# A change to a kernel

A Trainium2 kernel in raw Bass. Each change is traced through the code before it is run; then its result is given, and at the end why.

## The inputs

From the reference program:

~~~python
kernel_name = 'mk_gnn_ffn_d2_gnn_r8_9b8a14'
~~~

The reference program's inputs, by name, type and shape:

~~~text
x: float32 [1250, 512]
src: int32 [40000]
dst: int32 [40000]
L0_gnn_Ws_self: float32 [3, 512, 512]
L0_gnn_Ws_neigh: float32 [3, 512, 512]
L0_gnn_bs: float32 [3, 512]
L0_ffn_gate_w: float32 [16, 512]
L0_ffn_expert_bias: float32 [16]
L0_ffn_shared_gate_up: float32 [1024, 512]
L0_ffn_shared_down: float32 [512, 512]
L0_ffn_expert_gate_up: float32 [16, 1024, 512]
L0_ffn_expert_down: float32 [16, 512, 512]
L1_gnn_norm1_g: float32 [512]
L1_gnn_norm1_b: float32 [512]
L1_gnn_norm2_g: float32 [512]
L1_gnn_norm2_b: float32 [512]
L1_gnn_W_conv: float32 [512, 512]
L1_gnn_b_conv: float32 [512]
L1_gnn_Wq: float32 [512, 512]
L1_gnn_Wk: float32 [512, 512]
L1_gnn_Wv: float32 [512, 512]
L1_gnn_Wo: float32 [512, 512]
L1_gnn_proj: float32 [256, 64]
L1_ffn_input_patterns: float32 [256, 512]
L1_ffn_process_input_weights: float32 [1024, 256]
L1_ffn_process_values: float32 [1024, 256]
L1_ffn_output_input_weights: float32 [256, 256]
L1_ffn_output_patterns: float32 [256, 512]
~~~

## The kernel

This version passes the check below. Parts that the changes do not touch are left out, as marked.

~~~python
from contextlib import ExitStack
import concourse.bass as bass
import concourse.mybir as mybir
F32 = mybir.dt.float32
BF16 = mybir.dt.bfloat16
FP16 = mybir.dt.float16
I32 = mybir.dt.int32
U32 = mybir.dt.uint32
ALU = mybir.AluOpType
ACT = mybir.ActivationFunctionType
AX = mybir.AxisListType
N_TOK, D = 1250, 512
TP = 125
NT = N_TOK // TP
KD = D // 128
# ... lines 16 to 19 left out
RUNS = ECH // RUN
WIN = 40
KEYS = NT * WIN
PASSES = -(-N_TOK // WIN)
# ... lines 24 to 28 left out
NORM_EPS = 1e-5
# ... lines 30 to 37 stand in the diff
K_EPS = 1e-6
# ... lines 39 to 46 left out
    def up(self):
        self.n += 1
        return 1
def build(nc, a):
    with ExitStack() as ctx:
        def sb(name, shape, dt=F32):
            return ctx.enter_context(nc.sbuf_tensor("sb_" + name, shape, dt))[:]
        def sem(name):
            return ctx.enter_context(nc.semaphore(name))
# ... lines 56 to 59 left out
        adj_halves = a_reg[0:TP].bitcast(BF16).rearrange("p (s n h) -> p s n h", s=NT, h=2)
# ... lines 61 to 72 stand in the diff
        inv_deg = sb("inv_deg", [TP, NT])
# ... lines 74 to 92 left out
        slot_i = sb("slot_i", [TP, TOP_K, NT], I32)
        list_i = sb("list_i", [TP, NT, TOP_K], I32)
        tok_id = sb("tok_id", [TP, NT], I32)
# ... lines 96 to 111 stand in the diff
        dst_i = z_reg[0:TP, ECH:2 * ECH].bitcast(I32)
        tile_i = z_reg[0:TP, 2 * ECH:3 * ECH].bitcast(I32)
# ... lines 114 to 125 left out
        first_dst, base = (w_conv_flat[0:TP, 1600 + n * RUNS:1600 + (n + 1) * RUNS] for n in range(2))
# ... lines 127 to 137 left out
        self_sum = blk[0:TP, 1536:2560].rearrange("p (l d) -> p l d", d=D)
        gnn_parts = z_hi_mid + [htok_flat[:, 5 * D:].bitcast(BF16).rearrange("p (t n) -> p t n", n=D)]
# ... lines 140 to 148 stand in the diff
            return v.rearrange("p (t n) -> p t n", t=NT)
        aff, score, hot, prod = (by_tile(small(n)) for n in (0, 1, 2, 3))
        ones_hot = [by_tile(small(4 + k)) for k in range(TOP_K)]
        exp_iota, rank = by_tile(small(7)), by_tile(small(8))
        top8 = small(9)[:, 0:8 * NT].rearrange("p (t n) -> p t n", t=NT)
        top8_i = small(10)[:, 0:8 * NT].bitcast(U32).rearrange("p (t n) -> p t n", t=NT)
        top8_f = small(11)[:, 0:8 * NT].rearrange("p (t n) -> p t n", t=NT)
# ... lines 156 to 165 stand in the diff
        hid = blk[:, 1024:1536]
# ... lines 167 to 179 stand in the diff
        rows3 = blk[0:TP, 0:1536].rearrange("p (m d) -> p m d", d=D)
        attn = blk[:, 1536:2560].rearrange("p (t d) -> p t d", d=D)
# ... lines 182 to 235 left out
        bad_i = blk[0:1, 400:400 + NT].bitcast(I32)
# ... lines 237 to 244 stand in the diff
        list_zeroed, outs_filled, list_scattered = (sem(n) for n in ("list_zeroed", "outs_filled", "list_scattered"))
        ld_take = [sem(f"ld_take{r}") for r in range(NT)]
        out_stored = sem("out_stored")
        v_own, s_own, g_own = (sem(n) for n in ("vector_own", "scalar_own", "pool_own"))
# ... lines 249 to 255 left out
        deg_mm, deg_in, deg_turned, self_in, bias_added = (
            sem(n) for n in ("deg_mm", "deg_in", "deg_turned", "self_in", "bias_added"))
        ln_moments, ln_std, ln_out = (sem(n) for n in ("ln_moments", "ln_std", "ln_out"))
        turned, hT_in = sem("turned"), sem("hT_in")
        z_mm, z_hi, z_diff, z_mid, z_lo = (sem(n) for n in ("z_mm", "z_hi", "z_diff", "z_mid", "z_lo"))
# ... lines 261 to 278 stand in the diff
        DIAG_MM, KM_MM, KMAX_TURNED, K_BIAS_MM = 1, 9, 10, 11
        MEAN_W, HALF, V_ONES, DIAG, KM_READ, K_MAX8, K_DIAG, K_BIAS = 1, 4, 5, 6, 14, 15, 17, 19
        head_pe, head_vec, head_act = (sem("head_" + n) for n in ("pe", "vec", "act"))
# ... lines 282 to 340 left out
        v, s_, g_ = Count(), Count(), Count()
# ... lines 342 to 347 left out
        def turn_of(e, turn):
            return e.bass.s_assert_within(
                turn, 0, PASSES - 1,
                skip_runtime_bounds_check_because="there are PASSES turns at most")
        def run_of(e, run):
# ... lines 353 to 362 stand in the diff
            e.dma_start(x_res[0:112], x_dram[0:112]).then_inc(ld_x, 16)
            e.dma_start(x_res[112:TP], x_dram[112:TP]).then_inc(ld_x, 16)
            e.dma_start(blk[0:TP, 0:N_GNN * D], a["L0_gnn_bs"].partition_broadcast(TP)).then_inc(ld_w0, 16)
            e.dma_start(w_flat[:, 0:2 * KD * D], a["w_gnn"][:, 0:2 * KD * D]).then_inc(ld_w0, 16)
            e.dma_start(w_flat[:, 2 * KD * D:], a["w_gnn"][:, 2 * KD * D:]).then_inc(ld_w1, 16)
# ... lines 368 to 414 stand in the diff
            e.dma_start(n1[:, 0, :], a["L1_gnn_norm1_g"]).then_inc(ld_norms, 16)
# ... lines 416 to 431 left out
        def pool_take(e, i):
            for k in range(TOP_K):
                n = i * TOP_K + k
                r = n % NT
                if n >= NT:
                    e.wait_ge(take_added, n - NT + 1)
# ... lines 438 to 449 stand in the diff
            e.affine_select(out=ident, in_=ident, compare_op=ALU.not_equal, fill=1.0, base=0, pattern=[[-1, 128]],
                            channel_multiplier=1).then_inc(edge_pool, 1)
            e.iota(neg_iota, [[-1, TP]], base=0, channel_multiplier=0,
                   allow_small_or_imprecise_dtypes=True).then_inc(edge_pool, 1)
            e.iota(key_iota, [[1, KEYS]], base=0, channel_multiplier=0,
                   allow_small_or_imprecise_dtypes=True).then_inc(edge_pool, 1)
            e.iota(win_iota, [[WIN, PASSES - 1]], base=WIN, channel_multiplier=0,
                   allow_small_or_imprecise_dtypes=True).then_inc(edge_pool, 1)
# ... lines 458 to 466 left out
            e.wait_ge(node_sum, 3 * NT)
# ... lines 468 to 475 stand in the diff
            e.wait_ge(route_pool, TOK_IOTAS)
# ... lines 477 to 482 left out
            e.wait_ge(list_scattered, 16 * NT * TOP_K)
# ... lines 484 to 498 stand in the diff
                pool_take(e, i)
# ... lines 500 to 510 left out
            e.iota(iota16, [[1, 16]], base=0, channel_multiplier=0,
                   allow_small_or_imprecise_dtypes=True).then_inc(iota_ready, 1)
# ... lines 513 to 515 left out
        def act_silu(e, n):
# ... lines 517 to 520 left out
            e.activation(sil[:, n % 2, 0:w], psum[:, 2 + 2 * (n % 3), 0:w], ACT.Silu).then_inc(sil_ready, 1)
# ... lines 522 to 527 stand in the diff
                e.mul(qk[n // 2][:, 2 * (n % 2):2 * (n % 2) + 2, :].rearrange("p f n -> p (f n)"),
# ... lines 529 to 553 left out
        def scalar(e):
# ... lines 555 to 601 left out
                            act_std(e, 1, i)
# ... lines 603 to 610 stand in the diff
                e.copy(logits_t[:, o:o + w], psum[0:N_EXP, c % 2, 0:w]).then_inc(route_act, 1)
            e.wait_ge(route_pe, LOGITS_TURNED)
            e.activation(aff, psum[0:TP, 1, 0:NT * N_EXP].rearrange("p (t n) -> p t n", t=NT),
# ... lines 614 to 637 stand in the diff
# ... lines 638 to 640 left out
            e.wait_ge(experts_over, 1)
# ... lines 642 to 769 left out
        def vec_hidden(e, n):
            o, w, f = shared_steps[n]
            e.wait_ge(sil_ready, n + 1)
# ... lines 773 to 778 stand in the diff
                r = n % NT
                e.wait_ge(ld_take[r], 16 * (n // NT + 1))
                e.wait_ge(take_added, n)
                e.scalar_tensor_tensor(x_res[:, i, :], ring[:, r, :], gating[:, i, k:k + 1], x_res[:, i, :],
                                       ALU.mult, ALU.add).then_inc(take_added, 1)
# ... lines 784 to 887 left out
        def vector(e):
# ... lines 889 to 1071 left out
            e.tensor_tensor(picked, hot, ones_hot[2], ALU.add).then_inc(route_vec, 1)
# ... lines 1073 to 1093 stand in the diff
            e.wait_ge(route_vec, RANK_READ)
            for k in range(TOP_K):
                e.tensor_tensor(prod, ones_hot[k], rank, ALU.mult).then_inc(v_own, v.up())
                e.wait_ge(v_own, v.n)
                e.tensor_reduce(slot_f[:, :, k], prod, AX.X, ALU.add).then_inc(v_own, v.up())
# ... lines 1099 to 1129 stand in the diff
                    vec_normed(e, 2, i, htok[:, i, :])
# ... lines 1131 to 1284 left out
        def pe_shared_up(e, n):
            o, w, f = shared_steps[n]
            bg = 2 + 2 * (n % 3)
            w_gu, _ = expert_views(0)
# ... lines 1289 to 1296 left out
        def pe_turn_rows(e, g):
            e.wait_ge(s_row, g * 16 + 16)
            for k in range(KD):
                ins = e.transpose(psum[:, 0, k * 128:(k + 1) * 128], xg[:, k * 128:(k + 1) * 128], ident)
            ins.then_inc(s_xt, 1)
        def pe_turn_hidden(e, g, h):
            e.wait_ge(s_hid, g * 2 + h + 3)
            if h == 0:
                e.wait_ge(s_he, g * 2 + 2)
            for k in range(2):
# ... lines 1307 to 1314 stand in the diff
                for part in range(2):
                    if h == 1 and part == 1:
                        pe_turn_hidden(e, g, 0)
                    c = part * D_FF + h * HF
# ... lines 1319 to 1325 stand in the diff
                    pe_turn_hidden(e, g, 1)
                    pe_turn_rows(e, g + 1)
                if k % 2 == 0:
# ... lines 1329 to 1334 stand in the diff
                ins = e.matmul(psum[:, b, s * 256:(s + 1) * 256], qk[n][rows, h // 2, s * 128:(s + 1) * 128],
# ... lines 1336 to 1365 left out
        def tensor(e):
# ... lines 1367 to 1462 left out
            for i in range(NT):
# ... lines 1464 to 1470 stand in the diff
            e.wait_ge(route_pool, BEFORE)
# ... lines 1472 to 1475 left out
            group(e, psum[:, 0, 256:256 + N_EXP], [(ones_b, picked[:, j, :]) for j in range(NT)]).then_inc(route_pe, 1)
# ... lines 1477 to 1500 stand in the diff
                    e.wait_ge(hT_in, 4 * NT + DENSE_TILES)
                    e.wait_ge(ld_qkv, 16)
# ... lines 1503 to 1633 left out
        block = ctx.enter_context(nc.Block())
# ... lines 1635 to 1682 left out
~~~

## The check

Each version is built for the chip and then run in the instruction-level simulator with its race detector on. The run must end, and the outputs must be finite and agree with the reference within bounds. A version can fail by a data race, a semaphore race, a deadlock, NaN or inf, wrong values, a read of memory that it has not written, or a refusal by the build. The simulator fills memory that was never written with NaN and refuses most reads of bytes that still belong to an earlier tile.

## Change 1, to the kernel above

~~~diff
--- before.py
+++ after.py
@@ -30,8 +30,14 @@
 N_EXP, TOP_K, D_FF = 16, 3, 512
 HF = D_FF // 2
 SLOTS = 128
-MIN_BLOCKS = -(-N_TOK * TOP_K // SLOTS)
-MAX_BLOCKS = (N_TOK * TOP_K + N_EXP * SLOTS) // SLOTS
+UNIT = 32
+PER_BLOCK = SLOTS // UNIT
+MAX_UNITS = (N_TOK * TOP_K + N_EXP * (UNIT - 1)) // UNIT
+DUMMY = MAX_UNITS
+UNITS = MAX_UNITS + PER_BLOCK
+N_SLOTS = UNITS * UNIT
+FILL_FROM = N_SLOTS - 5 * SLOTS
+N_TURNS = N_EXP + 2
 W_UP = KD * 2 * D_FF
 HEADS, DH, M_FEAT, N_DENSE = 8, 64, 256, 256
 DENSE_TILES = -(-N_DENSE // TP)
@@ -61,12 +67,13 @@
         adj_lo, adj_hi = adj_halves[:, :, :, 0], adj_halves[:, :, :, 1]
         htok = sb("htok", [TP, NT, D])
         htok_flat = htok.rearrange("p t n -> p (t n)")
-        hT = sb("hT", [128, KD, N_TOK])
+        hT_conv = sb("hT_conv", [128, KD * N_TOK + KD * D])
+        hT = hT_conv[:, 0:KD * N_TOK].rearrange("p (k n) -> p k n", k=KD)
+        w_conv = hT_conv[:, KD * N_TOK:].rearrange("p (k n) -> p k n", k=KD)
         z_reg = sb("z_reg", [128, NT * D])
         z_hi_mid = [part.rearrange("p (t n) -> p t n", n=D)
                     for part in (z_reg[0:TP, 0:NT * D // 2].bitcast(BF16), z_reg[0:TP, NT * D // 2:].bitcast(BF16))]
         w_reg = sb("w_reg", [128, 2, 6 * 1024])
-        w_conv = sb("w_conv", [128, KD, D])
         w_conv_flat = w_conv.rearrange("p k n -> p (k n)")
         blk = sb("blk", [128, 3584])
         ident = sb("ident", [128, 128])
@@ -96,16 +103,16 @@
         picked = sb("picked", [TP, NT, N_EXP], BF16)
         before = sb("before", [TP, TP], BF16)
         ones_b = sb("ones_b", [TP, 128], BF16)
-        n_blk_i = sb("n_blk_i", [128, N_EXP + 1], I32)
-        n_blk_f = sb("n_blk_f", [128, N_EXP])
+        n_unit_i = sb("n_unit_i", [128, N_EXP], I32)
+        n_unit_f = sb("n_unit_f", [128, N_EXP])
         base_f = sb("base_f", [128, N_EXP])
         one16 = sb("one16", [128, N_EXP])
         sil = sb("sil", [128, 2, 418])
         n1 = sb("n1", [128, 2, KD])
         psum = ctx.enter_context(nc.psum_tensor("psum", [128, 8, 512], F32))
         rows_dram = nc.dram_tensor("rows", [N_TOK, D], F32).ap()
-        list_dram = nc.dram_tensor("slot_tokens", [MAX_BLOCKS * SLOTS, 1], I32).ap()
-        outs_dram = nc.dram_tensor("slot_outs", [MAX_BLOCKS * SLOTS, D], F32).ap()
+        list_dram = nc.dram_tensor("slot_tokens", [N_SLOTS, 1], I32).ap()
+        outs_dram = nc.dram_tensor("slot_outs", [N_SLOTS, D], F32).ap()
         x_dram = a["x"].rearrange("(t p) d -> p t d", p=TP)
         o_dram = a["out"].rearrange("(t p) d -> t p d", p=TP)
         src_i = z_reg[0:TP, 0:ECH].bitcast(I32)
@@ -140,9 +147,8 @@
         gnn_diff = htok[:, 3:5, :]
         normed = w_conv_flat[0:TP].rearrange("p (r n) -> p r n", r=4)
         rt = blk[0:TP, 16:16 + 2400]
-        zero_list = blk[:, 2600:2600 + MAX_BLOCKS].bitcast(I32)
+        zero_list = blk[:, 2600:2600 + N_SLOTS // 128].bitcast(I32)
         zero_rows = blk[:, 2660:3172]
-        SPARE = MAX_BLOCKS - MIN_BLOCKS
         def small(n, w=N_EXP * NT):
             return rt[:, n * w:(n + 1) * w]
         def by_tile(v):
@@ -156,10 +162,29 @@
         sel_aff = small(12)[:, 0:TOP_K * NT].rearrange("p (t n) -> p t n", t=NT)
         denom = small(12)[:, 40:40 + NT]
         slot_f = small(13)[:, 0:TOP_K * NT].rearrange("p (t n) -> p t n", t=NT)
-        blk_i = small(14)[:, 0:TOP_K * NT].bitcast(I32).rearrange("p (t n) -> p t n", t=NT)
-        blk_f = small(14)[:, 40:40 + TOP_K * NT].rearrange("p (t n) -> p t n", t=NT)
+        unit_i = small(14)[:, 0:TOP_K * NT].bitcast(I32).rearrange("p (t n) -> p t n", t=NT)
+        unit_f = small(14)[:, 40:40 + TOP_K * NT].rearrange("p (t n) -> p t n", t=NT)
         logits_t = htok_flat[0:N_EXP, 0:N_TOK]
         hid_s = z_reg[:, 0:KD * N_TOK].rearrange("p (k n) -> p k n", k=KD)
+        work = htok_flat[0:1, 1536:]
+        vals = work[:, 0:4 * N_EXP].rearrange("p (v n) -> p v n", v=4)
+        NUMBER, WHOLE, REST, FIRST = range(4)
+        kinds = work[:, 64:96].rearrange("p (a n) -> p a n", a=2)
+        kind_scan = work[:, 96:128].rearrange("p (a n) -> p a n", a=2)
+        places = work[:, 128:160].rearrange("p (a n) -> p a n", a=2)
+        at_turn = work[:, 160:160 + 2 * N_TURNS * N_EXP].rearrange("p (t n) -> p t n", n=N_EXP)
+        turn_vals = work[:, 736:736 + 8 * N_TURNS * N_EXP].rearrange("p (t v n) -> p t v n", v=4, n=N_EXP)
+        turn_iota = work[:, 3040:3040 + N_TURNS]
+        whole_i = work[:, 3060:3076].bitcast(I32)
+        pairs_i = work[:, 3076:3077].bitcast(I32)
+        in_pairs, blocks_in, blocks_to, to_need = (work[:, 3080 + n * N_TURNS:3080 + (n + 1) * N_TURNS] for n in range(4))
+        T_A, T_B = 0, N_TURNS
+        T_VALUE, T_BLOCK, T_NEED, T_PAIRS, T_TURNS, T_END = (
+            2 * N_TURNS, 8 * N_TURNS, 9 * N_TURNS, 10 * N_TURNS, 10 * N_TURNS + 1, 10 * N_TURNS + 2)
+        TAB = T_END + 1
+        tab_f = work[:, 3200:3200 + TAB]
+        turns_f = tab_f[:, 0:8 * N_TURNS].rearrange("p (v t) -> p v t", v=4)
+        tab_i = blk[0:1, 3230:3230 + TAB].bitcast(I32)
         shared_steps = [(o, w, f) for o, w in TOK_CHUNKS for f in range(KD)]
         xg = blk[:, 0:512]
         xgT = blk[:, 512:1024].rearrange("p (k n) -> p k n", k=KD)
@@ -167,13 +192,16 @@
         hidT = blk[:, 1536:2048].rearrange("p (k n) -> p k n", k=KD)
         silg = blk[:, 2048:2560].rearrange("p (h n) -> p h n", h=2)
         y_blk = blk[:, 2560:3072]
-        idx_all = blk[:, 3072:3072 + MAX_BLOCKS].bitcast(I32)
-        idx = blk[:, 3172:3173].bitcast(I32)
+        idx_all = blk[:, 3072:3072 + DUMMY + 1].bitcast(I32)
+        idx = blk[:, 3220:3221].bitcast(I32)
+        LAST_SLOT = 2
+        a_slots = (1, 0)
+        def expert_slot(slot):
+            return w_reg[:, slot, :] if slot < LAST_SLOT else hT_conv[:, 0:6 * 1024]
         def expert_views(slot):
-            w = w_reg[:, slot, :]
+            w = expert_slot(slot)
             return (w[:, 0:W_UP].rearrange("p (k n) -> p k n", k=KD),
                     w[:, W_UP:].rearrange("p (k n) -> p k n", k=KD))
-        slot_need = {x: 16 * (x // 2 + 1 + x % 2) for x in range(N_EXP)}
         ring = z_reg[0:TP, :].rearrange("p (r n) -> p r n", n=D)
         w_q, w_k, w_v = (w_reg[:, 1, n * 2048:(n + 1) * 2048].rearrange("p (k n) -> p k n", k=KD) for n in range(3))
         w_o = w_reg[:, 0, 0:2048].rearrange("p (k n) -> p k n", k=KD)
@@ -237,8 +265,9 @@
         ones_col = blk[0:TP, 420:421]
         top_s = blk[0:TP, 424:432]
         ld_edges, ld_x, ld_w0, ld_w1, ld_router = (sem("ld_" + n) for n in ("edges", "x", "w0", "w1", "router"))
-        ld_up = [sem(f"ld_slot{n}_up") for n in range(2)]
-        ld_down = [sem(f"ld_slot{n}_down") for n in range(2)]
+        ld_shared_up, ld_shared_down = (sem("ld_shared_" + n) for n in ("up", "down"))
+        ld_up = [sem(f"ld_slot{n}_up") for n in range(3)]
+        ld_down = [sem(f"ld_slot{n}_down") for n in range(3)]
         ld_wconv, ld_qkv, ld_wo, ld_norms, ld_last, ld_values = (
             sem("ld_" + n) for n in ("wconv", "qkv", "wo", "norms", "last", "values"))
         rows_stored = [sem(f"rows_stored{n}") for n in range(4)]
@@ -261,18 +290,18 @@
         self_mm, neigh_mm, self_added, node_sum, x_gnn = (
             sem(n) for n in ("self_mm", "neigh_mm", "self_added", "node_sum", "x_gnn"))
         route_pool, route_pe, route_act, route_vec = (sem("route_" + n) for n in ("pool", "pe", "act", "vec"))
-        TOK_IOTAS, BEFORE = 2, 4
+        TOK_IOTAS, TURN_IOTA, BEFORE = 2, 3, 5
         LOGITS_TURNED, RANKS = 4, 5
         AFF = 4
-        FILLS, ONES, PICKED, N_BLK, RANK_READ, SLOT, LIST = 2, 4, 5, 6, 7, 10, 11
+        FILLS, ONES, PICKED, RANK_READ, SLOT, LIST, TABLE = 2, 4, 5, 6, 9, 10, 11
         gate_mm, up_mm, sil_ready, hid_s_ready, down_mm, x_shared = (
             sem(n) for n in ("gate_mm", "up_mm", "sil_ready", "hid_s_ready", "down_mm", "x_shared"))
         s_pass, s_idx, s_col, s_row, s_out = (
             sem(n) for n in ("gather_may_go", "idx_in", "idx_column", "rows_in", "block_out"))
         s_xt, s_xe, s_gu, s_sil, s_hid, s_ht, s_he, s_dn, s_y = (sem(n) for n in (
             "x_turned", "x_copied", "gate_up", "silu", "hidden", "hid_turned", "hid_copied", "down", "block_y"))
-        s_exp, stored, experts_over, take_added = (
-            sem(n) for n in ("expert_done", "blocks_stored", "experts_over", "take_added"))
+        slot_free, stored, experts_over, take_added = (
+            sem(n) for n in ("slot_free", "blocks_stored", "experts_over", "take_added"))
         qkv_mm, qk_in, v_in, sq_ready = (sem(n) for n in ("qkv_mm", "qk_in", "v_in", "sq_ready"))
         prep_pe, prep_vec, bn_var, bn_std, xn_ready = (
             sem(n) for n in ("prep_pe", "prep_vec", "bn_var", "bn_std", "xn_ready"))
@@ -353,10 +382,32 @@
             return e.bass.s_assert_within(
                 run, 0, RUNS - 1,
                 skip_runtime_bounds_check_because="the loop ends before RUNS")
-        def block_of(e, g):
+        def unit_of(e, u):
             return e.bass.s_assert_within(
-                g, 0, MAX_BLOCKS - 1,
-                skip_runtime_bounds_check_because="the experts' blocks are at most MAX_BLOCKS in all")
+                u, 0, DUMMY,
+                skip_runtime_bounds_check_because="the experts' units are at most MAX_UNITS in all, and the dummy's")
+        def from_table(e, column, turn, low, high):
+            return e.value_load(tab_i[0:1, bass.ds(turn + column, 1)], min_val=low, max_val=high)
+        def number_of(e, kind, turn):
+            return from_table(e, T_VALUE * NUMBER + kind, turn, 0, N_EXP - 1)
+        def whole_of(e, turn):
+            return from_table(e, T_VALUE * WHOLE + T_A, turn, 1, N_TOK // SLOTS)
+        def rest_of(e, kind, turn):
+            return from_table(e, T_VALUE * REST + kind, turn, 1, PER_BLOCK)
+        def first_of(e, kind, turn):
+            return from_table(e, T_VALUE * FIRST + kind, turn, 0, DUMMY)
+        def block_at(e, turn):
+            return from_table(e, T_BLOCK, turn, 0, N_SLOTS // UNIT + 2 * N_TURNS)
+        def pairs_of(e):
+            return e.value_load(tab_i[0:1, T_PAIRS:T_PAIRS + 1], min_val=1, max_val=N_EXP // 2)
+        def turns_of(e):
+            return (e.value_load(tab_i[0:1, T_TURNS:T_TURNS + 1], min_val=2, max_val=N_EXP),
+                    e.value_load(tab_i[0:1, T_END:T_END + 1], min_val=3, max_val=N_TURNS - 1))
+        def sync_weights(e, x, slot):
+            w = expert_slot(slot)
+            one = a["w_expert"][bass.ds(x, 1)].rearrange("o p n -> (o p) n")
+            e.dma_start(w[:, 0:W_UP], one[:, 0:W_UP]).then_inc(ld_up[slot], 16)
+            e.dma_start(w[:, W_UP:], one[:, W_UP:]).then_inc(ld_down[slot], 16)
         def sync(e):
             e.dma_start(src_i, a["src"]).then_inc(ld_edges, 16)
             e.dma_start(dst_i, a["dst"]).then_inc(ld_edges, 16)
@@ -368,47 +419,40 @@
             e.dma_start(gate_w.rearrange("p k n -> p (k n)"), a["L0_ffn_gate_w"]).then_inc(ld_router, 16)
             e.dma_start(bias16, a["L0_ffn_expert_bias"].partition_broadcast(TP)).then_inc(ld_router, 16)
             e.wait_ge(z_lo, 3 * NT)
-            e.dma_start(w_reg[:, 0, 0:W_UP], a["w_shared"][:, 0:W_UP]).then_inc(ld_up[0], 16)
-            e.dma_start(w_reg[:, 0, W_UP:], a["w_shared"][:, W_UP:]).then_inc(ld_down[0], 16)
+            e.dma_start(w_reg[:, 0, 0:W_UP], a["w_shared"][:, 0:W_UP]).then_inc(ld_shared_up, 16)
+            e.dma_start(w_reg[:, 0, W_UP:], a["w_shared"][:, W_UP:]).then_inc(ld_shared_down, 16)
             for i in range(NT):
                 e.wait_ge(ln_out, NT + i + 1)
                 e.dma_start(rows_dram[tile(i), :], normed[:, i % 4, :]).then_inc(rows_stored[i % 4], 16)
-            e.wait_ge(self_mm, 3 * NT)
-            e.dma_start(w_reg[:, 1, 0:W_UP], a["w_expert"][0][:, 0:W_UP]).then_inc(ld_up[1], 16)
-            e.dma_start(w_reg[:, 1, W_UP:], a["w_expert"][0][:, W_UP:]).then_inc(ld_down[1], 16)
             for n in range(4):
                 e.wait_ge(rows_stored[n], 16 * len(range(n, NT, 4)))
             e.wait_ge(turned, 4 * NT)
-            e.dma_start(w_conv_flat, a["L1_gnn_W_conv"]).then_inc(ld_wconv, 16)
-            e.wait_ge(route_vec, N_BLK)
+            e.wait_ge(route_vec, TABLE)
             e.wait_ge(outs_filled, 16)
             e.sem_inc(s_xt, 1)
             e.sem_inc(s_hid, 2)
             e.sem_inc(s_he, 2)
             e.sem_inc(s_y, 1)
             e.sem_inc(s_out, 16)
-            e.wait_ge(down_mm, NT)
-            done = 0
-            for x in range(N_EXP):
-                if x + 1 < N_EXP:
-                    if x >= 1:
-                        e.wait_ge(s_exp, x)
-                    e.dma_start(w_reg[:, x % 2, 0:W_UP], a["w_expert"][x + 1][:, 0:W_UP]).then_inc(ld_up[x % 2], 16)
-                    e.dma_start(w_reg[:, x % 2, W_UP:], a["w_expert"][x + 1][:, W_UP:]).then_inc(ld_down[x % 2], 16)
-                else:
-                    e.wait_ge(s_exp, x)
-                    e.dma_start(w_reg[:, 1, :], a["w_qkv"]).then_inc(ld_qkv, 16)
-                number = e.value_load(n_blk_i[0:1, x:x + 1], min_val=1, max_val=10)
-                with e.Fori(0, number) as i:
-                    block = done + i
-                    e.wait_ge(s_y, block + 2)
-                    e.dma_start(outs_dram[bass.ds(block_of(e, block) * SLOTS, SLOTS), :], y_blk).then_inc(s_out, 16)
-                done = e.snap(done + number)
-            e.wait_ge(s_out, done * 16 + 16)
-            e.sem_inc(stored, 1)
+            pairs = pairs_of(e)
+            with e.Fori(0, pairs) as pair:
+                for j in range(2):
+                    for kind, slot in ((T_A, a_slots[j]), (T_B, LAST_SLOT)):
+                        x = number_of(e, kind, pair * 2 + j)
+                        free = 2 * j + (2 if kind == T_B else 1)
+                        e.wait_ge(slot_free, pair * 4 + free)
+                        sync_weights(e, x, slot)
+            turns, end = turns_of(e)
+            with e.Fori(turns, end) as turn:
+                x = number_of(e, T_B, turn)
+                free = from_table(e, T_NEED, turn, 4, 3 * N_TURNS)
+                e.wait_ge(slot_free, free)
+                sync_weights(e, x, LAST_SLOT)
+            e.dma_start(w_reg[:, 1, :], a["w_qkv"]).then_inc(ld_qkv, 16)
             e.wait_ge(take_added, TOP_K * DENSE_TILES)
             e.wait_ge(experts_over, 1)
             e.dma_start(w_reg[:, 0, 0:KD * D], a["w_last"][:, 0:KD * D]).then_inc(ld_wo, 16)
+            e.dma_start(w_conv_flat, a["L1_gnn_W_conv"]).then_inc(ld_wconv, 16)
             e.wait_ge(take_added, TOP_K * NT)
             for n, name in enumerate(("L1_gnn_b_conv", "L1_gnn_norm2_g", "L1_gnn_norm2_b")):
                 e.dma_start(rows3[:, n, :], a[name].partition_broadcast(TP)).then_inc(ld_norms, 16)
@@ -438,12 +482,16 @@
                 e.indirect_dma_start(
                     ring[:, r, :], None, outs_dram,
                     bass.IndirectOffsetOnAxis(ap=slot_i[:, k, i:i + 1], axis=0)).then_inc(ld_take[r], 16)
-        def pool_gather(e, g, column):
-            e.tensor_copy(idx, column).then_inc(s_col, 1)
+        def pool_gather(e, g, unit, rows):
+            e.tensor_copy(idx, idx_all[:, bass.ds(unit_of(e, unit), 1)]).then_inc(s_col, 1)
             e.wait_ge(s_col, g + 1)
             e.sem_inc(s_pass, 1)
-            e.indirect_dma_start(xg, None, rows_dram,
-                                 bass.IndirectOffsetOnAxis(ap=idx, axis=0)).then_inc(s_row, 16)
+            e.indirect_dma_start(xg[0:rows], None, rows_dram,
+                                 bass.IndirectOffsetOnAxis(ap=idx[0:rows], axis=0)).then_inc(s_row, 16)
+        def pool_rest(e, kind, turn, g, unit):
+            with e.Fori(0, rest_of(e, kind, turn)) as i:
+                e.wait_ge(s_xt, g + i + 1)
+                pool_gather(e, g + i, unit + i, UNIT)
         def gpsimd(e):
             e.memset(ident, 0.0).then_inc(edge_pool, 1)
             e.wait_ge(edge_pool, 1)
@@ -468,8 +516,10 @@
             e.iota(exp_iota, [[0, NT], [1, N_EXP]], base=0, channel_multiplier=0,
                    allow_small_or_imprecise_dtypes=True).then_inc(route_pool, 1)
             e.iota(tok_id, [[TP, NT]], base=0, channel_multiplier=1).then_inc(route_pool, 1)
+            e.iota(turn_iota, [[1, N_TURNS]], base=1, channel_multiplier=0,
+                   allow_small_or_imprecise_dtypes=True).then_inc(route_pool, 1)
             e.memset(before, 1.0).then_inc(route_pool, 1)
-            e.wait_ge(route_pool, 3)
+            e.wait_ge(route_pool, BEFORE - 1)
             e.affine_select(out=before, in_=before, compare_op=ALU.is_gt, fill=0.0, base=0, pattern=[[1, TP]],
                             channel_multiplier=-1).then_inc(route_pool, 1)
             e.wait_ge(route_vec, LIST)
@@ -484,15 +534,27 @@
             for n in range(4):
                 e.wait_ge(rows_stored[n], 16 * len(range(n, NT, 4)))
             e.wait_ge(outs_filled, 16)
-            total = e.value_load(n_blk_i[0:1, N_EXP:N_EXP + 1], min_val=N_EXP, max_val=MAX_BLOCKS)
-            e.dma_start(idx_all, list_dram.rearrange("(p c) o -> p (c o)", p=128)).then_inc(s_idx, 16)
-            e.wait_ge(s_idx, 16)
-            with e.Fori(0, total) as g:
-                e.wait_ge(s_xt, g + 1)
-                pool_gather(e, g, idx_all[:, bass.ds(block_of(e, g), 1)])
+            e.wait_ge(route_vec, TABLE)
+            for j in range(PER_BLOCK):
+                e.dma_start(idx_all[j * UNIT:(j + 1) * UNIT, :],
+                            list_dram.rearrange("(p c) o -> p (c o)", p=UNIT)[:, j:j + DUMMY + 1]).then_inc(s_idx, 16)
+            turns, end = turns_of(e)
+            e.wait_ge(s_idx, 16 * PER_BLOCK)
+            with e.Fori(0, turns) as turn:
+                g = block_at(e, turn)
+                pool_rest(e, T_B, turn, g, first_of(e, T_B, turn))
+                g = g + rest_of(e, T_B, turn)
+                unit = first_of(e, T_A, turn)
+                whole = whole_of(e, turn)
+                with e.Fori(0, whole) as i:
+                    e.wait_ge(s_xt, g + i + 1)
+                    pool_gather(e, g + i, unit + i * PER_BLOCK, SLOTS)
+                pool_rest(e, T_A, turn, g + whole, unit + whole * PER_BLOCK)
+            with e.Fori(turns, end) as turn:
+                pool_rest(e, T_B, turn, block_at(e, turn), first_of(e, T_B, turn))
+            total = block_at(e, end)
             e.wait_ge(s_xt, total + 1)
-            e.sem_inc(s_pass, 1)
-            pool_gather(e, total, idx_all[:, 0:1])
+            pool_gather(e, total, DUMMY, UNIT)
             e.wait_ge(stored, 1)
             e.wait_ge(down_mm, NT)
             for i in range(NT):
@@ -522,6 +584,29 @@
         def act_copy_rows(e, g):
             e.wait_ge(s_xt, g + 2)
             e.copy(xgT.rearrange("p k n -> p (k n)"), psum[:, 0, :]).then_inc(s_xe, 1)
+        def act_block(e, g, unit):
+            for h in range(2):
+                e.wait_ge(s_gu, g * 2 + h + 1)
+                e.activation(silg[:, h, :], psum[:, 1 + h, 0:HF], ACT.Silu).then_inc(s_sil, 1)
+            act_copy_rows(e, g + 1)
+            e.wait_ge(s_dn, g + 1)
+            e.wait_ge(s_out, g * 16 + 16)
+            e.copy(y_blk, psum[:, 5, :]).then_inc(s_y, 1)
+            e.wait_ge(s_y, g + 2)
+            e.dma_start(outs_dram[bass.ds(unit_of(e, unit) * UNIT, SLOTS), :], y_blk).then_inc(s_out, 16)
+        def act_unit(e, g, unit):
+            e.wait_ge(s_gu, g * 2 + 2)
+            e.activation(silg[:, 0, 0:128], psum[:, 1, 0:128], ACT.Silu).then_inc(s_sil, 2)
+            act_copy_rows(e, g + 1)
+            e.wait_ge(s_dn, g + 1)
+            e.wait_ge(s_out, g * 16 + 16)
+            e.copy(y_blk[:, 0:128], psum[:, 5, 0:128]).then_inc(s_y, 1)
+            e.wait_ge(s_y, g + 2)
+            e.dma_start(outs_dram[bass.ds(unit_of(e, unit) * UNIT, UNIT), :].rearrange("t (c n) -> c t n", c=KD),
+                        y_blk[:, 0:128]).then_inc(s_out, 16)
+        def act_rest(e, kind, turn, g, unit):
+            with e.Fori(0, rest_of(e, kind, turn)) as i:
+                act_unit(e, g + i, unit + i)
         def act_projected(e, n):
             if n < 4:
                 e.wait_ge(qkv_mm, n + 1)
@@ -603,8 +688,8 @@
             e.wait_ge(route_vec, 1)
             e.dma_start(list_dram.rearrange("(p c) o -> p (c o)", p=128), zero_list).then_inc(list_zeroed, 16)
             e.wait_ge(route_vec, 2)
-            e.dma_start(outs_dram[MIN_BLOCKS * SLOTS:, :].rearrange("(b p) d -> p b d", p=SLOTS),
-                        zero_rows.unsqueeze(1).to_broadcast([128, SPARE, D])).then_inc(outs_filled, 16)
+            e.dma_start(outs_dram[FILL_FROM:, :].rearrange("(b p) d -> p b d", p=SLOTS),
+                        zero_rows.unsqueeze(1).to_broadcast([128, (N_SLOTS - FILL_FROM) // SLOTS, D])).then_inc(outs_filled, 16)
             e.wait_ge(x_gnn, NT)
             for c, (o, w) in enumerate(TOK_CHUNKS):
                 e.wait_ge(route_pe, c + 1)
@@ -614,24 +699,26 @@
                          ACT.Sigmoid).then_inc(route_act, 1)
             for n in range(len(shared_steps)):
                 act_silu(e, n)
-            e.wait_ge(route_vec, N_BLK)
+            e.wait_ge(route_vec, TABLE)
             e.wait_ge(down_mm, NT)
             e.wait_ge(x_shared, NT)
             e.wait_ge(outs_filled, 16)
             act_copy_rows(e, 0)
-            done = 0
-            for x in range(N_EXP):
-                number = e.value_load(n_blk_i[0:1, x:x + 1], min_val=1, max_val=10)
-                with e.Fori(0, number) as i:
-                    block = done + i
-                    for h in range(2):
-                        e.wait_ge(s_gu, block * 2 + h + 1)
-                        e.activation(silg[:, h, :], psum[:, 1 + h, 0:HF], ACT.Silu).then_inc(s_sil, 1)
-                    act_copy_rows(e, block + 1)
-                    e.wait_ge(s_dn, block + 1)
-                    e.wait_ge(s_out, block * 16 + 16)
-                    e.copy(y_blk, psum[:, 5, :]).then_inc(s_y, 1)
-                done = e.snap(done + number)
+            turns, end = turns_of(e)
+            with e.Fori(0, turns) as turn:
+                g = block_at(e, turn)
+                act_rest(e, T_B, turn, g, first_of(e, T_B, turn))
+                g = g + rest_of(e, T_B, turn)
+                unit = first_of(e, T_A, turn)
+                whole = whole_of(e, turn)
+                with e.Fori(0, whole) as i:
+                    act_block(e, g + i, unit + i * PER_BLOCK)
+                act_rest(e, T_A, turn, g + whole, unit + whole * PER_BLOCK)
+            with e.Fori(turns, end) as turn:
+                act_rest(e, T_B, turn, block_at(e, turn), first_of(e, T_B, turn))
+            total = block_at(e, end)
+            e.wait_ge(s_out, total * 16 + 16)
+            e.sem_inc(stored, 1)
             for t in range(DENSE_TILES + 4):
                 for i in of_tiles(t, 4, 0, DENSE_TILES):
                     e.wait_ge(turned, 4 * NT + i + 1)
@@ -773,6 +860,82 @@
             e.wait_ge(up_mm, n + 1)
             e.tensor_tensor(hid_s[:, f, o:o + w], sil[:, n % 2, 0:w], psum[:, 3 + 2 * (n % 3), 0:w],
                             ALU.mult).then_inc(hid_s_ready, 1)
+        def vec_turn_values(e):
+            e.tensor_scalar(kinds[:, 0, :], vals[:, WHOLE, :], 1.0, None, ALU.is_ge).then_inc(v_own, v.up())
+            e.scalar_tensor_tensor(vals[:, REST, :], vals[:, WHOLE, :], -float(PER_BLOCK), n_unit_f[0:1], ALU.mult,
+                                   ALU.add).then_inc(v_own, v.up())
+            e.tensor_copy(vals[:, NUMBER, :], exp_iota[0:1, 0, :]).then_inc(v_own, v.up())
+            e.wait_ge(v_own, v.n)
+            e.scalar_tensor_tensor(kinds[:, 1, :], n_unit_f[0:1], 1.0, kinds[:, 0, :], ALU.is_ge,
+                                   ALU.subtract).then_inc(v_own, v.up())
+            e.tensor_tensor_scan(kind_scan[:, 0, :], one16[0:1], kinds[:, 0, :], 0.0, ALU.mult,
+                                 ALU.add).then_inc(v_own, v.up())
+            e.wait_ge(v_own, v.n)
+            e.tensor_tensor_scan(kind_scan[:, 1, :], one16[0:1], kinds[:, 1, :], 0.0, ALU.mult,
+                                 ALU.add).then_inc(v_own, v.up())
+            e.wait_ge(v_own, v.n)
+            e.tensor_tensor(places, kinds, kind_scan, ALU.mult).then_inc(v_own, v.up())
+            e.wait_ge(v_own, v.n)
+            e.wait_ge(route_pool, TURN_IOTA)
+            for n in range(2):
+                e.tensor_tensor(at_turn[:, n * N_TURNS:(n + 1) * N_TURNS, :],
+                                places[:, n:n + 1, :].to_broadcast([1, N_TURNS, N_EXP]),
+                                turn_iota.unsqueeze(2).to_broadcast([1, N_TURNS, N_EXP]),
+                                ALU.is_equal).then_inc(v_own, v.up())
+            e.wait_ge(v_own, v.n)
+            for n in range(4):
+                e.tensor_tensor(turn_vals[:, :, n, :], at_turn, vals[:, n:n + 1, :].to_broadcast([1, 2 * N_TURNS, N_EXP]),
+                                ALU.mult).then_inc(v_own, v.up())
+        def vec_table(e):
+            e.wait_ge(v_own, v.n)
+            e.tensor_reduce(turns_f.rearrange("p v t -> p t v"), turn_vals, AX.X, ALU.add).then_inc(v_own, v.up())
+            e.tensor_scalar(pairs_i, kind_scan[:, 0, N_EXP - 1:], 1.0, None, ALU.add).then_inc(v_own, v.up())
+            e.wait_ge(v_own, v.n)
+            e.tensor_scalar(turns_f[:, WHOLE:REST + 1, :], turns_f[:, WHOLE:REST + 1, :], 1.0, None,
+                            ALU.max).then_inc(v_own, v.up())
+            e.tensor_scalar(turns_f[:, FIRST, :], turns_f[:, FIRST, :], float(DUMMY), None, ALU.add).then_inc(v_own, v.up())
+            e.tensor_single_scalar(pairs_i, pairs_i, 1, ALU.arith_shift_right).then_inc(v_own, v.up())
+            e.wait_ge(v_own, v.n)
+            e.tensor_copy(tab_f[:, T_PAIRS:T_PAIRS + 1], pairs_i).then_inc(v_own, v.up())
+            e.tensor_tensor(blocks_in, turns_f[:, WHOLE, T_A:T_A + N_TURNS], turns_f[:, REST, T_A:T_A + N_TURNS],
+                            ALU.add).then_inc(v_own, v.up())
+            e.wait_ge(v_own, v.n)
+            two = tab_f[:, T_TURNS:T_TURNS + 1]
+            e.tensor_scalar(two, tab_f[:, T_PAIRS:T_PAIRS + 1], 2.0, None, ALU.mult).then_inc(v_own, v.up())
+            e.wait_ge(v_own, v.n)
+            e.scalar_tensor_tensor(tab_f[:, T_END:T_END + 1], two, 1.0, kind_scan[:, 1, N_EXP - 1:], ALU.add,
+                                   ALU.max).then_inc(v_own, v.up())
+            e.tensor_scalar(in_pairs, turn_iota, two, None, ALU.is_le).then_inc(v_own, v.up())
+            e.tensor_scalar(to_need, turn_iota, two, 2.0, ALU.add, ALU.add).then_inc(v_own, v.up())
+            e.wait_ge(v_own, v.n)
+            e.tensor_tensor(blocks_in, blocks_in, in_pairs, ALU.mult).then_inc(v_own, v.up())
+            e.scalar_tensor_tensor(tab_f[:, T_NEED:T_NEED + N_TURNS], turn_iota, 2.0, to_need, ALU.mult,
+                                   ALU.min).then_inc(v_own, v.up())
+            e.wait_ge(v_own, v.n)
+            e.tensor_tensor(blocks_in, blocks_in, turns_f[:, REST, T_B:T_B + N_TURNS], ALU.add).then_inc(v_own, v.up())
+            e.memset(in_pairs, 1.0).then_inc(v_own, v.up())
+            e.wait_ge(v_own, v.n)
+            e.tensor_tensor_scan(blocks_to, in_pairs, blocks_in, 0.0, ALU.mult, ALU.add).then_inc(v_own, v.up())
+            e.wait_ge(v_own, v.n)
+            e.tensor_tensor(tab_f[:, T_BLOCK:T_BLOCK + N_TURNS], blocks_to, blocks_in, ALU.subtract).then_inc(v_own, v.up())
+            e.wait_ge(v_own, v.n)
+            e.tensor_copy(tab_i, tab_f).then_inc(route_vec, 1)
+        def vec_block(e, g):
+            for h in range(2):
+                e.wait_ge(s_sil, g * 2 + h + 1)
+                e.tensor_tensor(hid[:, h * HF:(h + 1) * HF], silg[:, h, :], psum[:, 1 + h, HF:2 * HF],
+                                ALU.mult).then_inc(s_hid, 1)
+                e.wait_ge(s_ht, g * 2 + h + 1)
+                e.tensor_copy(hidT[:, 2 * h:2 * h + 2, :].rearrange("p k n -> p (k n)"),
+                              psum[:, 3 + h, 0:256]).then_inc(s_he, 1)
+        def vec_unit(e, g):
+            e.wait_ge(s_sil, g * 2 + 2)
+            e.tensor_tensor(hid[:, 0:128], silg[:, 0, 0:128], psum[:, 1, 128:256], ALU.mult).then_inc(s_hid, 2)
+            e.wait_ge(s_ht, g * 2 + 2)
+            e.tensor_copy(hidT[:, 0, :], psum[:, 3, 0:128]).then_inc(s_he, 2)
+        def vec_rest(e, kind, turn, g):
+            with e.Fori(0, rest_of(e, kind, turn)) as i:
+                vec_unit(e, g + i)
         def vec_take(e, i):
             for k in range(TOP_K):
                 n = i * TOP_K + k
@@ -1073,21 +1236,24 @@
             for n in range(3):
                 vec_hidden(e, n)
             e.wait_ge(route_pe, RANKS)
-            e.tensor_scalar(n_blk_i[:, 0:N_EXP], psum[:, 0, 256:256 + N_EXP], float(SLOTS - 1), float(SLOTS),
-                            ALU.add, ALU.max).then_inc(v_own, v.up())
-            e.wait_ge(v_own, v.n)
-            e.tensor_single_scalar(n_blk_i[:, 0:N_EXP], n_blk_i[:, 0:N_EXP], SLOTS.bit_length() - 1,
+            e.tensor_scalar(n_unit_i, psum[:, 0, 256:256 + N_EXP], float(UNIT - 1), None, ALU.add).then_inc(v_own, v.up())
+            e.tensor_scalar(whole_i, psum[0:1, 0, 256:256 + N_EXP], -1.0, 0.0, ALU.add, ALU.max).then_inc(v_own, v.up())
+            e.wait_ge(v_own, v.n)
+            e.tensor_single_scalar(n_unit_i, n_unit_i, UNIT.bit_length() - 1,
                                    ALU.arith_shift_right).then_inc(v_own, v.up())
-            e.wait_ge(v_own, v.n)
-            e.tensor_copy(n_blk_f, n_blk_i[:, 0:N_EXP]).then_inc(v_own, v.up())
-            e.wait_ge(v_own, v.n)
-            e.tensor_tensor_scan(base_f, one16, n_blk_f, 0.0, ALU.mult, ALU.add).then_inc(v_own, v.up())
-            e.wait_ge(v_own, v.n)
-            e.tensor_copy(n_blk_i[:, N_EXP:N_EXP + 1], base_f[:, N_EXP - 1:N_EXP]).then_inc(route_vec, 1)
-            e.wait_ge(route_vec, N_BLK)
-            e.tensor_tensor(base_f, base_f, n_blk_f, ALU.subtract).then_inc(v_own, v.up())
-            e.wait_ge(v_own, v.n)
-            e.tensor_scalar(base_f, base_f, float(SLOTS), None, ALU.mult).then_inc(v_own, v.up())
+            e.tensor_single_scalar(whole_i, whole_i, SLOTS.bit_length() - 1,
+                                   ALU.arith_shift_right).then_inc(v_own, v.up())
+            e.wait_ge(v_own, v.n)
+            e.tensor_copy(n_unit_f, n_unit_i).then_inc(v_own, v.up())
+            e.tensor_copy(vals[:, WHOLE, :], whole_i).then_inc(v_own, v.up())
+            e.wait_ge(v_own, v.n)
+            e.tensor_tensor_scan(base_f, one16, n_unit_f, 0.0, ALU.mult, ALU.add).then_inc(v_own, v.up())
+            e.wait_ge(v_own, v.n)
+            e.tensor_tensor(base_f, base_f, n_unit_f, ALU.subtract).then_inc(v_own, v.up())
+            e.wait_ge(v_own, v.n)
+            e.tensor_scalar(vals[:, FIRST, :], base_f[0:1], -float(DUMMY), None, ALU.add).then_inc(v_own, v.up())
+            e.wait_ge(v_own, v.n)
+            e.tensor_scalar(base_f, base_f, float(UNIT), None, ALU.mult).then_inc(v_own, v.up())
             e.wait_ge(v_own, v.n)
             e.tensor_tensor(rank, psum[0:TP, 0, 0:NT * N_EXP].rearrange("p (t n) -> p t n", t=NT),
                             base_f[0:TP].unsqueeze(1).to_broadcast([TP, NT, N_EXP]), ALU.add).then_inc(route_vec, 1)
@@ -1099,31 +1265,33 @@
                 e.wait_ge(v_own, v.n)
                 e.tensor_copy(slot_i[:, k, :], slot_f[:, :, k]).then_inc(route_vec, 1)
             e.wait_ge(route_vec, SLOT)
-            e.tensor_single_scalar(blk_i, slot_i.rearrange("p k t -> p t k"), SLOTS.bit_length() - 1,
+            e.tensor_single_scalar(unit_i, slot_i.rearrange("p k t -> p t k"), UNIT.bit_length() - 1,
                                    ALU.arith_shift_right).then_inc(v_own, v.up())
             e.wait_ge(v_own, v.n)
-            e.tensor_scalar(blk_f, blk_i, -float(SLOTS * MAX_BLOCKS - 1), None, ALU.mult).then_inc(v_own, v.up())
-            e.wait_ge(v_own, v.n)
-            e.scalar_tensor_tensor(list_i, slot_f, float(MAX_BLOCKS), blk_f, ALU.mult, ALU.add).then_inc(route_vec, 1)
-            for n in range(3, len(shared_steps)):
+            e.tensor_scalar(unit_f, unit_i, -float(N_SLOTS - 1), None, ALU.mult).then_inc(v_own, v.up())
+            e.wait_ge(v_own, v.n)
+            e.scalar_tensor_tensor(list_i, slot_f, float(UNITS), unit_f, ALU.mult, ALU.add).then_inc(route_vec, 1)
+            vec_hidden(e, 3)
+            vec_turn_values(e)
+            vec_hidden(e, 4)
+            vec_table(e)
+            for n in range(5, len(shared_steps)):
                 vec_hidden(e, n)
             for i in range(NT):
                 e.wait_ge(down_mm, i + 1)
                 e.tensor_tensor(x_res[:, i, :], x_res[:, i, :], psum[0:TP, 2 + i % 6, :], ALU.add).then_inc(x_shared, 1)
             e.wait_ge(down_mm, NT)
-            done = 0
-            for x in range(N_EXP):
-                number = e.value_load(n_blk_i[0:1, x:x + 1], min_val=1, max_val=10)
-                with e.Fori(0, number) as i:
-                    block = done + i
-                    for h in range(2):
-                        e.wait_ge(s_sil, block * 2 + h + 1)
-                        e.tensor_tensor(hid[:, h * HF:(h + 1) * HF], silg[:, h, :], psum[:, 1 + h, HF:2 * HF],
-                                        ALU.mult).then_inc(s_hid, 1)
-                        e.wait_ge(s_ht, block * 2 + h + 1)
-                        e.tensor_copy(hidT[:, 2 * h:2 * h + 2, :].rearrange("p k n -> p (k n)"),
-                                      psum[:, 3 + h, 0:256]).then_inc(s_he, 1)
-                done = e.snap(done + number)
+            turns, end = turns_of(e)
+            with e.Fori(0, turns) as turn:
+                g = block_at(e, turn)
+                vec_rest(e, T_B, turn, g)
+                g = g + rest_of(e, T_B, turn)
+                whole = whole_of(e, turn)
+                with e.Fori(0, whole) as i:
+                    vec_block(e, g + i)
+                vec_rest(e, T_A, turn, g + whole)
+            with e.Fori(turns, end) as turn:
+                vec_rest(e, T_B, turn, block_at(e, turn))
             e.wait_ge(x_shared, NT)
             for t in range(DENSE_TILES + 3):
                 for i in of_tiles(t, 3, 0, DENSE_TILES):
@@ -1307,8 +1475,9 @@
                 ins = e.transpose(psum[:, 3 + h, k * 128:(k + 1) * 128],
                                   hid[:, h * HF + k * 128:h * HF + (k + 1) * 128], ident)
             ins.then_inc(s_ht, 1)
-        def pe_block(e, x, g):
-            w_gu, w_dn = expert_views((x + 1) % 2)
+        def pe_block(e, slot, landing, g):
+            w_gu, w_dn = expert_views(slot)
+            e.wait_ge(ld_up[slot], landing)
             e.wait_ge(s_xe, g + 1)
             e.wait_ge(s_hid, g * 2 + 2)
             for h in range(2):
@@ -1319,7 +1488,7 @@
                     ins = group(e, psum[:, 1 + h, part * HF:(part + 1) * HF],
                                 [(xgT[:, k, :], w_gu[:, k, c:c + HF]) for k in range(KD)])
                 ins.then_inc(s_gu, 1)
-            e.wait_ge(ld_down[(x + 1) % 2], slot_need[x])
+            e.wait_ge(ld_down[slot], landing)
             e.wait_ge(s_y, g + 1)
             for k in range(KD):
                 if k == 2:
@@ -1329,6 +1498,35 @@
                     e.wait_ge(s_he, g * 2 + k // 2 + 3)
                 ins = e.matmul(psum[:, 5, :], hidT[:, k, :], w_dn[:, k, :], start=(k == 0), stop=(k == KD - 1))
             ins.then_inc(s_dn, 1)
+        def pe_unit(e, slot, landing, g):
+            w_gu, w_dn = expert_views(slot)
+            e.wait_ge(ld_up[slot], landing)
+            e.wait_ge(s_xe, g + 1)
+            e.wait_ge(s_hid, g * 2 + 2)
+            for k in range(KD):
+                both = w_gu[:, k, :].rearrange("p (u n) -> p u n", u=2)
+                for c in range(PER_BLOCK):
+                    ins = e.matmul(psum[c * UNIT:(c + 1) * UNIT, 1, 0:256].rearrange("p (u n) -> p u n", u=2),
+                                   xgT[:, k, 0:UNIT], both[:, :, c * 128:(c + 1) * 128], start=(k == 0),
+                                   stop=(k == KD - 1))
+            ins.then_inc(s_gu, 2)
+            pe_turn_rows(e, g + 1)
+            e.wait_ge(s_he, g * 2 + 2)
+            e.wait_ge(s_hid, g * 2 + 4)
+            e.transpose(psum[:, 3, 0:128], hid[:, 0:128], ident).then_inc(s_ht, 2)
+            e.wait_ge(ld_down[slot], landing)
+            e.wait_ge(s_y, g + 1)
+            e.wait_ge(s_he, g * 2 + 4)
+            for k in range(KD):
+                for c in range(PER_BLOCK):
+                    ins = e.matmul(psum[c * UNIT:(c + 1) * UNIT, 5, 0:128], hidT[:, 0, k * UNIT:(k + 1) * UNIT],
+                                   w_dn[:, k, c * 128:(c + 1) * 128], start=(k == 0), stop=(k == KD - 1))
+            ins.then_inc(s_dn, 1)
+        def pe_rest(e, kind, turn, slot, landing, g):
+            with e.Fori(0, rest_of(e, kind, turn)) as i:
+                pe_unit(e, slot, landing, g + i)
+        def pe_slot_free(e):
+            e.matmul(psum[0:1, 6, 0:2], ident[:, 0:1], ident[:, 0:2], start=True, stop=True).then_inc(slot_free, 1)
         def pe_features(e, n, h, b):
             rows = slice(64 * (h % 2), 64 * (h % 2) + 64)
             for s in range(2):
@@ -1464,7 +1662,8 @@
                 ins = e.transpose(psum[0:TP, 1, i * N_EXP:(i + 1) * N_EXP], logits_t[:, tile(i)],
                                   ident[0:N_EXP, 0:N_EXP])
             ins.then_inc(route_pe, 1)
-            e.wait_ge(ld_up[0], 16)
+            pe_slot_free(e)
+            e.wait_ge(ld_shared_up, 16)
             for n in range(3):
                 pe_shared_up(e, n)
             e.wait_ge(route_vec, PICKED)
@@ -1477,24 +1676,35 @@
             for n in range(3, len(shared_steps)):
                 pe_shared_up(e, n)
             e.wait_ge(hid_s_ready, len(shared_steps))
-            e.wait_ge(ld_down[0], 16)
+            pe_slot_free(e)
+            e.wait_ge(ld_shared_down, 16)
             _, w_dn = expert_views(0)
             for i in range(NT):
                 if i >= 6:
                     e.wait_ge(x_shared, i - 5)
                 group(e, psum[0:TP, 2 + i % 6, :], [(hid_s[:, k, tile(i)], w_dn[:, k, :])
                                                     for k in range(KD)]).then_inc(down_mm, 1)
-            e.wait_ge(route_vec, RANK_READ)
+            e.wait_ge(route_vec, TABLE)
             e.wait_ge(x_shared, NT)
+            pe_slot_free(e)
             pe_turn_rows(e, 0)
-            done = 0
-            for x in range(N_EXP):
-                e.wait_ge(ld_up[(x + 1) % 2], slot_need[x])
-                number = e.value_load(n_blk_i[0:1, x:x + 1], min_val=1, max_val=10)
-                with e.Fori(0, number) as i:
-                    pe_block(e, x, done + i)
-                done = e.snap(done + number)
-                e.matmul(psum[0:1, 6, 0:2], ident[:, 0:1], ident[:, 0:2], start=True, stop=True).then_inc(s_exp, 1)
+            pairs = pairs_of(e)
+            turns, end = turns_of(e)
+            with e.Fori(0, pairs) as pair:
+                for j in range(2):
+                    turn = pair * 2 + j
+                    g = block_at(e, turn)
+                    pe_rest(e, T_B, turn, LAST_SLOT, turn * 16 + 16, g)
+                    pe_slot_free(e)
+                    g = g + rest_of(e, T_B, turn)
+                    whole = whole_of(e, turn)
+                    with e.Fori(0, whole) as i:
+                        pe_block(e, a_slots[j], pair * 16 + 16, g + i)
+                    pe_rest(e, T_A, turn, a_slots[j], pair * 16 + 16, g + whole)
+                    pe_slot_free(e)
+            with e.Fori(turns, end) as turn:
+                pe_rest(e, T_B, turn, LAST_SLOT, turn * 16 + 16, block_at(e, turn))
+                pe_slot_free(e)
             e.matmul(psum[0:1, 6, 0:2], ident[:, 0:1], ident[:, 0:2], start=True, stop=True).then_inc(experts_over, 1)
             for i in range(NT):
                 if i == DENSE_TILES:
~~~

### Trace

1. Hunks in order.
 - Constants: UNIT 32, PER_BLOCK 4, MAX_UNITS = (3750+496)//32 = 132, DUMMY 132, UNITS 136, N_SLOTS 4352, FILL_FROM 3712, N_TURNS 18.
 - `hT_conv` joins hT (5000 columns) and w_conv (2048).
 - `n_unit_i`, `n_unit_f` replace `n_blk_*`; the two DRAM tensors are resized, and so is `zero_list`.
 - New views: `work` (htok partition 0, from column 1536), `tab_i` at blk 3230, `idx_all` of 133 columns, `idx` at 3220, a third weight slot in `hT_conv`.
 - Semaphores: `ld_shared_*`, three `ld_up`/`ld_down`, `slot_free`, TABLE.
 - Sync loads weights by table; Pool gathers 32 or 128 rows; ACT now stores outputs.
 - Vector builds the table; PE gets `pe_unit` and `pe_slot_free`.
 - The W_conv load moves after `experts_over`.

2. List layout. `list_i` = slot*136 - unit*4351. With slot = 32u+p this is 136p+u, which matches `"(p c) o -> p (c o)", p=UNIT`. Row group j of `idx_all` loads columns j to j+132, at most 135, so column u holds units u to u+3 for a whole block. The float product is about 592k, exact in fp32. Four loads raise `s_idx`, and the wait is the full 64.

3. Table extents. T_BLOCK 144, T_NEED 162, T_PAIRS 180, T_END 182, TAB 183; `tab_i` ends at 3413, below 3584. `work` ends at 1536+3383 = 4919, below 5120. Every column is written: values by the reduce, the rest by named ops. The iota into `turn_iota` follows `e.wait_ge(node_sum, 3 * NT)`, after the GNN use of those columns of htok. `BEFORE - 1` is 4, the count after the memset.

4. Unit arithmetic. Count 128: whole = 127>>7 = 0, rest 4, kind B. Count 129: whole 1, rest 1. Count 1250: whole 9, the declared maximum. Count 0 has both kinds 0 and place 0, which the iota from 1 never matches.

5. Does each slot load wait for the right `slot_free`? Three increments precede the loop: logits turned, all shared-up matmuls read, all shared-down done. First pair: slot 1 at 1, slot 2 at 2 (hT no longer read), slot 0 at 3, slot 2 again at 4 after turn 0's B part. For pair p, slot 1's previous use ends at 3+4(p-1)+2 = 4p+1, and B of turn 2p-1 ends at 4p+2; both equal the waits. Tail, with two = 2*pairs: turn two needs 2two+2, and min(2(two+1), 2two+3) gives it. Turn two+1 gives 2two+4, turn two+2 gives 2two+5. All agree.

6. Landing waits. Slot 2 is loaded once per turn, so turn*16+16 fits; slots 0 and 1 once per pair. QKV into slot 1 follows a tail wait of at least 2two+2, past slot 1's last release at 2two+1. W_o and W_conv wait `experts_over`. Slot 2's bytes that overlap `normed` are free after the `rows_stored` and `turned` waits.

7. `pe_slot_free` writes bank 6. The second call follows all `hid_s_ready`, hence all reads of that bank; the third follows `x_shared` NT. The first comes after the logits, and the GNN bank evacuations that would precede it are in left-out lines.

8. `pe_unit`, g=0. `s_hid` 2 comes from Sync. Matmuls fill four 32-partition ranges of bank 1. The Trainium skill's PSUM page makes `first_mm` clearing per bank and quadrant, so four interleaved chains do not disturb one another; column tiles may share a bank. `s_gu` becomes 2, `s_sil` 2, `s_hid` 4, the transpose waits 4, `s_ht` 2, `s_he` 4, and down waits 4. A middle trip adds 2 each. hid is laid out (c,t) by n; hidT columns k*32 give the right stationary operand, and the store `"t (c n) -> c t n"` undoes it. Source [128,128] against destination [4,32,128] has equal element order; whether the builder matches such shapes is not printed.

9. Reuse of `y_blk`, `xgT`, bank 0. The copy waits `s_out` g*16+16; the turn of g+1 waits `s_xe` g+1 earlier in `pe_unit`; the copy to xgT waits `s_xt` g+2, issued after the gate-up matmuls, which complete in order. The store waits `s_y` g+2 after its own copy. At the end ACT waits `s_out` total*16+16 before `stored`. Closed.

10. Does vector read the table before it lands? `turns_of(e)` in vector has no wait on TABLE. But `tensor_copy(tab_i, tab_f)` precedes `vec_hidden` 5 onwards; PE's down matmuls wait all `hid_s_ready`, and vector waits `down_mm` NT. The skill calls the VectorE queue strict FIFO, yet no own wait names that copy, so the order rests on those later instructions.

11. Partial first gather. Turn 0 begins with a B rest: only `xg[0:32]` is written, yet `pe_turn_rows` turns all 128 partitions. Rows 32 to 124 hold routing data in columns 16 to 512. Rows 125 to 127 of those columns: the printed writers use `0:TP`; any full-height writer is in left-out lines. Only `xgT[:, k, 0:UNIT]` is used, so the extra columns are harmless if transpose passes values through.

12. Dummy A turn. With an odd number of A experts, the last turn has whole = max(0,1) = 1, rest 1, first 132. The block covers rows 4224 to 4352, which fits. Its rest unit is 132+4 = 136: `idx_all` ends at column 132, and the store would begin at row 4352 of 4352. That is out of bounds. With an even number no such turn runs. The mean load is 3750/16 = 234, well above 128, so all sixteen in kind A, hence even, is plausible; the counts are not printed.

13. Fill: 3712 is unit 116, and at least 118 units are written, so no row of the outputs is left unwritten. B dummies use unit 132, 32 rows, legal.

14. Forecast. No certain fault appears on the printed lines. The riskiest accesses are the unit-136 rest, which depends on the parity of the A experts, and the rows 125 to 127 at the first turn; `xgT[:, k, 0:UNIT]` keeps the latter out of the results. A pass is slightly favoured; a failure would most likely be a read of unwritten bytes or one out of bounds.

Verdict before the run: it passes the check (chance of passing: 56 in 100).

### Result

The version produced NaN or inf.

~~~text
NonfiniteError: psum has 1536 nan elements, 2.34375%
~~~

## Trying a fix

Step 11 found it: `xg` rows 125 to 127 are unwritten when `pe_turn_rows` turns all 128. Three rows by 512 columns are the message's 1536 of 65536 `psum` elements, read whole by `act_copy_rows`. Pool must write all of `xg` before its first 32-row gather.

~~~diff
--- before.py
+++ after.py
@@ -536,4 +536,6 @@
             e.wait_ge(outs_filled, 16)
             e.wait_ge(route_vec, TABLE)
+            e.memset(xg, 0.0).then_inc(route_pool, 1)
+            e.wait_ge(route_pool, BEFORE + 1)
             for j in range(PER_BLOCK):
                 e.dma_start(idx_all[j * UNIT:(j + 1) * UNIT, :],
~~~

The memset follows TABLE, when routing should be done with these columns, and Pool waits for it before any gather, so every turned row is finite. It makes `route_pool` six, likely unused elsewhere, after the printed waits on lower counts. What remains is the unit-136 rest of step 12, reached only with an odd number of A experts, and any later fault that the NaN hid. Chance of passing: 70 in 100.

The patched version passed the check.

The run confirms that finite `xg` rows end the NaN; it was not run on a chip. The patch cures the unwritten read and keeps the change. Its wait also holds back the four `idx_all` loads, though only the first gather needs it. "Pool must write all of `xg`" is too strong: the message's count covers rows 125 to 127 alone, so writing those, from Pool or another engine that can write SBUF, should do (not run). That no left-out line counts on `route_pool`, or still uses those columns of `blk` after TABLE, was guessed. That none had filled rows 125 to 127 rests on the message's count.

## Why change 1 failed

Deciding rule, from the stated check and the message: NaN that an instruction like the `e.copy` out of `psum` reads on the way fails, whether or not its value is used later. Before the change, the gather of all 128 rows into `xg` protected the transposes and the copy.

By the code, a chip would discard those columns too, provided its transpose keeps values apart as the simulator's did (not run); the zeros would then change no output there.

The trace in hindsight. Step 11 reached the place and dropped it: "Only `xgT[:, k, 0:UNIT]` is used, so the extra columns are harmless if transpose passes values through." It assumed that only values used by a matmul count. The printed `e.copy(xgT.rearrange("p k n -> p (k n)"), psum[:, 0, :])` reads the whole bank before any matmul can leave columns out. The step had the 32-row first gather right, and REST is never below 1, so that gather is certain.

Step 14 named those rows as a risk but favoured a pass for the same reason. Whether a left-out line wrote them could not be read from the printed code.

Step 9's `s_xt` count of g+2 belongs to `act_copy_rows(e, g)`. For the copy after the turn of g+1 the count is g+3, and the order that the step concludes still holds.

Step 12's unit 136 still follows from the arithmetic, and the patched version has those lines unchanged; no run showed an odd number of A experts.

To carry over. When a change narrows a load into a buffer that a later instruction still reads at full height, find who last wrote the rows no longer loaded; discarding the results later does not satisfy a checker that rejects NaN on the way.
